# A change to a kernel

A Trainium2 kernel in raw Bass. Each change is traced through the code before it is run; then its result is given, and at the end why.

## The inputs

From the reference program:

~~~python
kernel_name = 'mk_conv_attn_hybrid_d2_conv_nhwc128_81caf2'
~~~

The reference program's inputs, by name, type and shape:

~~~text
x: float32 [2, 64, 64, 128]
L0_conv_W_in: float32 [512, 128]
L0_conv_conv_w: float32 [256, 1, 3, 3]
L0_conv_conv_b: float32 [256]
L0_conv_x_proj_w: float32 [4, 40, 256]
L0_conv_dt_proj_w: float32 [4, 256, 8]
L0_conv_dt_proj_b: float32 [4, 256]
L0_conv_A_logs: float32 [1024, 16]
L0_conv_Ds: float32 [1024]
L0_conv_ln_w: float32 [256]
L0_conv_ln_b: float32 [256]
L0_conv_W_out: float32 [128, 256]
L1_attn_W: float32 [384, 128]
L1_attn_b: float32 [384]
L1_ffn_sigma: float32 [16]
L1_ffn_phi: float32 [4096, 16]
L1_ffn_M_u: float32 [4, 3, 128, 128]
L1_ffn_M_phi_plus: float32 [4, 16, 128, 128]
L1_ffn_M_phi_minus: float32 [4, 16, 128, 128]
L1_ffn_log_weights: float32 [4]
L1_ffn_gumbel: float32 [4]
~~~

## The kernel

This version passes the check below. Parts that the changes do not touch are left out, as marked.

~~~python
from contextlib import ExitStack
import concourse.bass as bass
import numpy as np
from concourse import mybir
fp32 = mybir.dt.float32
fp32r = mybir.dt.float32r
ALU = mybir.AluOpType
ACT = mybir.ActivationFunctionType
ds = bass.ds
P = 128
NB, H, W, C = 2, 64, 64, 128
T = H * W
DI = 256
DT2 = DI // P
NK, NS, NR = 4, 16, 8
WIN = 16
L = 512
# ... lines 18 to 23 stand in the diff
    if order == 0:
        v = view[:, ds(group * 1024, 1024)].rearrange("p (w i j) -> p i w j", w=4, i=WIN)
        return v[:, half * 8:half * 8 + 8]
    v = view.rearrange("p (w x) -> p w x", w=4)[:, :, ds(group * 256, 256)]
    v = v.rearrange("p w (j i) -> p i w j", j=WIN)
    return v[:, half * 8:half * 8 + 8]
def start_counts(nc, semaphores):
    with nc.Block() as block:
        @block.sync
        def _(sp):
            for x in semaphores:
                for one in x if isinstance(x, list) else [x]:
                    sp.sem_inc(one, START)
def constants(nc, m, io):
    with ExitStack() as ctx:
        sb = lambda n, s, d=fp32: ctx.enter_context(nc.sbuf_tensor(n, s, d))
# ... lines 40 to 49 left out
        ps = [ctx.enter_context(nc.psum_tensor(f"wps{i}", [P, 512], fp32)) for i in range(8)]
# ... lines 51 to 149 left out
        def _(pe):
# ... lines 151 to 171 left out
            last.then_inc(multiplied, 1)
            for i in range(NK * DT2):
                last = pe.transpose(ps[2 + i // 4][0:NR, (i % 4) * P:(i % 4) * P + P], dtp[:, i, :], m.ident[:, :])
            last.then_inc(multiplied, 1)
# ... lines 176 to 182 stand in the diff
        w_conv = sb("w_conv_in", [P, 2, DT2, 9, P], fp32r)
# ... lines 184 to 192 stand in the diff
        block = ctx.enter_context(nc.Block())
        NG = H // WIN
        def rows(r):
            return x_ch[:, 2 * L * r:2 * L * r + 2 * L].rearrange("p (i j) -> p i j", j=W)
# ... lines 197 to 199 left out
        def _(sp):
            x_b = io["x"][ds(b, 1), :, :].rearrange("b (t p) c -> p (b t) c", p=P)
            for i in range(4):
                sp.dma_start(x_tok[:, 8 * i:8 * i + 8, :], x_b[:, 8 * i:8 * i + 8, :]).then_inc(s["x_in"][i], 16)
# ... lines 204 to 222 stand in the diff
        def _(pe):
            for c in range(NCH):
                if c % 2 == 0:
                    pe.wait_ge(s["x_in"][c // 2], START + b * 16 + 16)
                if c >= 2:
                    pe.wait_ge(s["x_ch"], START + b * NCH + (c - 1))
                for i in range(4):
                    last = pe.transpose(pt[c % 2][:, i * P:i * P + P], x_tok[:, 4 * c + i, :], m.ident[:, :])
                last.then_inc(s["x_t"], 1)
            pe.wait_ge(s["w_in"], START + b * 16 + 16)
            pe.wait_ge(s["gn"], START + b * 5 + 1)
# ... lines 234 to 240 stand in the diff
                        pe.wait_ge(s["gated"], START + b * 17 + g * 4 + (2 * half + t))
                        for tap in range(9):
                            di, dj = divmod(tap, 3)
# ... lines 244 to 257 stand in the diff
                act.wait_ge(s["x_t"], START + b * NCH + (c + 1))
                act.copy(x_ch[:, c * L:c * L + L], pt[c % 2][:, :]).then_inc(s["x_ch"], 1)
            act.wait_ge(s["gn"], START + b * 5 + 4)
            act.activation(dev[:, 3:4], dev[:, 2:3], ACT.Sqrt, bias=m.eps[:, 0:1]).then_inc(s["gn_sqrt"], 1)
            act.sem_inc(s["gated"], 1)
# ... lines 263 to 269 stand in the diff
                        src = pc[t][:, :].rearrange("p (i w j) -> p i w j", i=8, w=4)
                        act.activation(scan_order(m.s1[:, t, :], 0, g, half), src, ACT.Silu,
                                       bias=m.conv_b[:, t:t + 1])
                        act.activation(scan_order(m.s2[:, t, :], 1, g, half), src, ACT.Silu,
# ... lines 274 to 280 stand in the diff
            dve.memset(low[:, :, :].bitcast(fp32), 0.0).then_inc(s["padded"], 1)
            for c in range(NCH):
                dve.wait_ge(s["x_ch"], START + b * NCH + (c + 1))
                dve.bn_stats(stats[:, c, :], x_ch[:, c * L:c * L + L]).then_inc(s["stats"], 1)
            dve.wait_ge(s["stats"], START + b * NCH + NCH)
# ... lines 286 to 299 left out
            def centre(r):
                dve.tensor_scalar(rows(r), rows(r), dev[:, 5:6], dev[:, 4:5], ALU.subtract,
                                  ALU.mult).then_inc(s["centred"], 1)
            def keep_low(r):
                dve.wait_ge(s["high"], START + b * NG + (r + 1))
                dve.tensor_tensor(inner(low, r), rows(r), inner(high, r).bitcast(fp32),
                                  ALU.subtract).then_inc(s["normed"], 2 if r == NG - 1 else 1)
            centre(0)
            for r in range(NG):
# ... lines 309 to 318 stand in the diff
class Chunk:
    def __init__(self, b, k, i, place, parity, first=False, last=False):
        self.k, self.parity, self.first, self.last = k, parity, first, last
        self.g = b * (NK * NCH) + (i + k * NCH)
        self.q = b * (NK * NCH * NS) + (i * NS + k * NCH * NS)
        self.start = place == 0
        self.backward = k >= 2
        self.at = (i * -L + (NCH - 1) * L) if self.backward else i * L
def chunk_stream(eng, b, body):
    for k in range(NK):
        after = Chunk(b, k + 1, 0, 0, 0) if k + 1 < NK else None
        head = Chunk(b, k, 0, 0, 0, first=k == 0)
        tail = Chunk(b, k, NCH - 1, NCH - 1, 1, last=k == NK - 1)
        body(head, Chunk(b, k, 1, 1, 1))
        with eng.Fori(0, (NCH - 2) // 2) as j:
            odd, even = (Chunk(b, k, j * 2 + 1, 1, 1), Chunk(b, k, j * 2 + 2, 2, 0))
# ... lines 335 to 351 stand in the diff
        state = sb("state", [P, 4, DT2, L])
# ... lines 353 to 382 stand in the diff
                at = 2 * d * NB4 * P * P
                src = m.diag_dram[c.parity, at:at + 2 * NB4 * P * P].rearrange("(n p q) -> p n q", n=2 * NB4, p=P)
                sp.dma_start(diag[:, d % 2, :, :, :].rearrange("p n i q -> p (n i) q"), src).then_inc(
                    s[f"diag_in{d % 2}"], 16)
            def widen_c(c, group):
                if not (c.first and group < 2):
                    sp.wait_ge(s["read_out"], START + c.q + (4 * group - 4))
                rows = m.c_dram[c.parity, 4 * group:4 * group + 4, :].rearrange("n l -> (n l)").partition_broadcast(P)
                sp.dma_start(c_wide[:, group % 2, :, :].rearrange("p n l -> p (n l)"), rows).then_inc(
# ... lines 392 to 398 stand in the diff
                    load_diag(c, 1)
# ... lines 400 to 406 stand in the diff
                if nxt:
                    sp.wait_ge(s["c_stored"], START + nxt.g * 32 + 32)
                    load_diag(nxt, 0)
                    widen_c(nxt, 0)
                    load_diag(nxt, 1)
                    widen_c(nxt, 1)
# ... lines 413 to 449 stand in the diff
                elif n % 4 == 1:
                    pe.wait_ge(s[f"diag_in{n // 4 % 2}"], START + c.g * 32 + (16 * (n // 8) + 16))
                for t in range(DT2):
                    if not (c.first and n < 2):
# ... lines 454 to 461 left out
                    last.then_inc(s["driven"], 1)
            def sum_y(c, n):
                if n == 0:
                    pe.wait_ge(s["y_kept"], START + c.g)
                pe.wait_ge(s["read_out"], START + c.q + (n + 1))
# ... lines 467 to 471 left out
                last.then_inc(s["summed"], 1)
            def turn_y(c, t):
                if t == 0:
                    pe.wait_ge(s["y_kept"], START + c.g + 1)
                    pe.wait_ge(s["step_max"], START + c.g * 2 + (2 if c.last else 6 if c.following else 4))
                    pe.wait_ge(s["b_kept"], START + c.g + (1 if c.last else 2))
                else:
                    pe.wait_ge(s["y_added"], START + c.g * 2 + 1)
                for i in range(NB4):
                    last = pe.transpose(p_b[:, i * P:i * P + P], y_tok[:, i, t * P:t * P + P], m.ident[:, :])
# ... lines 482 to 493 stand in the diff
                    if not c.first and n in (6, 7):
# ... lines 495 to 508 stand in the diff
                    if n >= 3:
                        sum_y(c, n - 3)
                    elif not c.first:
                        sum_y(Before(c), NS + n - 3)
                if c.last:
                    sum_y(c, NS - 3)
                    sum_y(c, NS - 2)
                    sum_y(c, NS - 1)
                    turn_y(c, 0)
                    turn_y(c, 1)
# ... lines 519 to 550 stand in the diff
                    act.wait_ge(s["x_kept"], START + c.g * 2 + 2)
                if not (c.first and n < 2):
                    act.wait_ge(s["driven"], START + c.q * 2 + (2 * n - 2))
                for i in range(NB4):
                    last = act.activation(scaled[:, i, :], xu_tok[:, c.parity, i, :], ACT.Copy,
                                          scale=b_tok[:, c.parity, i, n:n + 1])
                last.then_inc(s["scaled"], 1)
            def decays(c, n, t):
                if n == 0:
                    act.wait_ge(s["step"], START + c.g + 1)
                if not (c.first and n < 2):
# ... lines 562 to 589 stand in the diff
                        decays(c, n, 1)
                    times_b(c, 2)
                for n in range(NS):
                    of, at = following(c, nxt, n + 2)
# ... lines 594 to 596 left out
                    of, at = following(c, nxt, n + 3)
                    if of and at % 2 == 0:
                        times_b(of, at)
# ... lines 600 to 619 stand in the diff
                    pool.wait_ge(s[f"c_in{n // 4 % 2}"], START + c.g * 32 + (16 * (n // 8) + 16))
                if not (c.first and n < 4):
                    pool.wait_ge(s["summed"], START + c.q + (n - 3))
                wide = c_wide[:, n // 4 % 2, n % 4, :].unsqueeze(1).broadcast_to([P, DT2, L])
                pool.tensor_tensor(read[:, n % 4, :, :], state[:, n % 4, :, :], wide,
                                   ALU.mult).then_inc(s["read_out"], 1)
                end = 0 if c.backward else L - 1
# ... lines 627 to 649 stand in the diff
                if t == 0:
                    if not (c.first and n < 4):
                        dve.wait_ge(s["read_out"], START + c.q + (n - 3))
                        dve.wait_ge(s["carried"], START + c.g * ODD + (n // 2 - 1))
                dve.tensor_tensor_scan(flip(state[:, n % 4, t, :], c), flip(decay[:, n % 2, t, :], c),
                                       flip(p_drive[:, n % 2, t, :], c), 0.0 if c.start else carry[:, n, t:t + 1],
                                       ALU.mult, ALU.add).then_inc(s["scanned"], 1)
# ... lines 657 to 663 stand in the diff
                    column = (c.at // W)
                    y = m.y[:, t, :].rearrange("p (h w) -> p w h", w=W)[:, ds(column, L // H), :]
                    p = p_b[:, :].rearrange("p (w h) -> p w h", h=H)
# ... lines 667 to 681 stand in the diff
                    add_y(c, 1)
            chunk_stream(dve, b, body)
class Before:
    def __init__(self, c):
        self.g, self.q, self.first = c.g + -1, c.q + -NS, False
        self.last, self.following = False, not c.last
        self.last = False
        self.k = c.k - 1 if c.start else c.k
        self.backward = self.k >= 2
        if c.start:
            self.at = 0 if self.backward else (NCH - 1) * L
        else:
            self.at = c.at + (L if self.backward else -L)
# ... lines 695 to 698 left out
def out_semaphores(nc, ctx):
    return {n: ctx.enter_context(nc.semaphore("o_" + n)) for n in OUT_SEMAPHORES}
def norm_and_project(nc, m, io, b):
    s = m.sem_c
    RING = 4
    with ExitStack() as ctx:
        sb = lambda n, sh, d=fp32: ctx.enter_context(nc.sbuf_tensor(n, sh, d))
        ps = lambda n, sh: ctx.enter_context(nc.psum_tensor(n, sh, fp32))
        gate = sb("gate_in", [P, 2, DT2, 2 * L])
# ... lines 708 to 720 left out
        def half(tile, c):
# ... lines 722 to 736 left out
        def _(pe):
# ... lines 738 to 752 left out
            def project(c):
                pe.wait_ge(s["gated"], START + n0 + (c + 1))
                if c >= 2:
                    pe.wait_ge(s["added"], START + n0 + (c - 1))
                for i in range(4):
                    for t in range(DT2):
                        last = pe.matmul(p_out[c % 2][:, i, :], work[:, c % RING, t, i * P:i * P + P], m.w_o[:, t, :],
                                         start=t == 0, stop=t == DT2 - 1)
                last.then_inc(s["product"], 1)
# ... lines 762 to 769 left out
        def _(act):
# ... lines 771 to 782 left out
            def affine(c):
                act.wait_ge(s["scaled"], START + n0 + (c + 1))
                for t in range(DT2):
                    last = act.activation(work[:, c % RING, t, :], centred[:, c % RING, t, :], ACT.Identity,
                                          bias=m.ln_b[:, t:t + 1], scale=m.ln_w[:, t:t + 1])
# ... lines 788 to 805 left out
        def _(dve):
# ... lines 807 to 813 left out
            def scale(c):
# ... lines 815 to 834 left out
NEAR = 256
VECTORS = 8
BASE, DIFF, NBLK = 16, 28, 42
GROUPS = [
# ... lines 839 to 846 left out
CHUNKS = (2, 3, 1, 0)
# ... lines 848 to 867 left out
def columns(name, vector, lag):
    at = BEGIN.get(name, 0)
# ... lines 870 to 876 left out
def attention_and_taps(nc, m, io, t_out_dram):
    NBLK = T // L
    with ExitStack() as ctx:
        sb = lambda n, sh, d=fp32: ctx.enter_context(nc.sbuf_tensor(n, sh, d))
        ps = lambda n, sh: ctx.enter_context(nc.psum_tensor(n, sh, fp32))
# ... lines 882 to 901 left out
        two = sb("taps_pairs", [P, 4, L])
# ... lines 903 to 972 left out
        def _(pe):
# ... lines 974 to 980 left out
            def project(j, w):
                for b in range(NB):
                    if w == 0:
                        pe.wait_ge(s["n_ch"], 2 * j + b + 1)
                        after(pe, "k", 2 * j)
                    else:
                        pe.wait_ge(s["qk_max"], 4 * j + b + 1)
                    pe.matmul(pq[b][:, :], m.w_attn[:, w, :], n_ch[:, b, :], start=True, stop=True).then_inc(s["qk_mm"], 1)
# ... lines 989 to 1000 left out
            def chunk(j, i):
# ... lines 1002 to 1118 left out
                    pool.tensor_tensor(two[:, m2, :], late_by(2 * m2), late_by(2 * m2 + 1), ALU.add).then_inc(f["summed"], 1)
                pool.tensor_copy(vec[:, 0, :], late_by(0)).then_inc(f["summed"], 1)
                pool.tensor_tensor(vec[:, 1, :], late_by(0), late_by(2), ALU.add).then_inc(f["summed"], 1)
                pool.tensor_tensor(vec[:, 2, :], late_by(0), late_by(4), ALU.add).then_inc(f["summed"], 1)
                pool.tensor_tensor(far[:, 0, :], late_by(4), late_by(6), ALU.add).then_inc(f["summed"], 1)
            def last_sums():
                pool.wait_ge(f["summed"], 8)
                pool.tensor_copy(vec[:, 4, :], two[:, 0, :]).then_inc(f["summed"], 1)
                pool.tensor_tensor(vec[:, 5, :], two[:, 0, :], two[:, 1, :], ALU.add).then_inc(f["summed"], 1)
                pool.tensor_tensor(vec[:, 6, :], two[:, 0, :], two[:, 2, :], ALU.add).then_inc(f["summed"], 1)
                pool.tensor_tensor(far[:, 1, :], two[:, 2, :], two[:, 3, :], ALU.add).then_inc(f["summed"], 1)
                pool.wait_ge(f["summed"], 12)
                pool.tensor_tensor(vec[:, 3, :], vec[:, 1, :], far[:, 0, :], ALU.add).then_inc(f["summed"], 1)
                pool.tensor_tensor(vec[:, 7, :], vec[:, 5, :], far[:, 1, :], ALU.add).then_inc(f["summed"], 1)
# ... lines 1133 to 1297 left out
def sources(nc, m):
    NT = T // P
    with ExitStack() as ctx:
        sb = lambda n, s, d=fp32: ctx.enter_context(nc.sbuf_tensor(n, s, d))
# ... lines 1302 to 1309 left out
        past = m.acc
        pt = [ctx.enter_context(nc.psum_tensor(f"upt{i}", [P, 512], fp32)) for i in range(4)]
# ... lines 1312 to 1378 left out
        def _(pe):
            for b in range(NB):
# ... lines 1381 to 1388 left out
                for i in range(8):
                    par, chunk = divmod(i, 4)
# ... lines 1391 to 1400 left out
def spectral(nc, m, io, out):
    with ExitStack() as keep:
# ... lines 1403 to 1405 left out
        m.taps_dram = nc.dram_tensor("taps_scratch", [VECTORS, 2, KF * 2, HALF + PAD], fp32, kind="Internal").ap()
# ... lines 1407 to 1422 left out
def filter_and_mix(nc, m, io):
    with ExitStack() as ctx:
        sb = lambda n, sh, d=fp32: ctx.enter_context(nc.sbuf_tensor(n, sh, d))
# ... lines 1426 to 1430 left out
        shared = blocks[:, 48:56, :].rearrange("p (r k) c -> p r k c", k=2)
# ... lines 1432 to 1452 left out
        def _(sp):
            def load(name, k):
                at, home = BEGIN.get(name, 0), HOME[name]
                view = window[home][:, :, 0:2 * WIDTH[home]].rearrange("p z (k w) -> p z k w", k=2)
                for v, low, top in RUNS[name]:
                    width = top - low + P + 1
                    for z in range(2):
                        rows = m.taps_dram[v, z][ds(k * 2, 2), :]
# ... lines 1461 to 1496 left out
        def _(pe):
# ... lines 1498 to 1505 left out
            def slot(n, i):
                g, source = divmod(i, 2)
                full, diagonal = GROUPS[g]
# ... lines 1509 to 1514 left out
                for j, (v, lag, blk) in enumerate(full):
                    if i in (16, 18) and v == 1:
                        half = "w" if i == 16 else "v"
# ... lines 1518 to 1574 left out
        def _(dve):
# ... lines 1576 to 1587 left out
            def scale_weights(n, k, kind):
                for r in range(1, FRACS):
                    dve.wait_ge(s["built"], START + n * 8 + (4 * kind + 1 + r))
                    weight = m.frac_filter[:, r, ds(k, 1)]
                    ins = dve.scalar_tensor_tensor(mix_now[:, kind, r, :], m_sum[:, r, :], weight,
# ... lines 1593 to 1616 left out
            def join(n, i):
# ... lines 1618 to 1621 left out
                to = filtered[:, (g - 6) // 2 % 2, source, :, g % 2 * NEAR:g % 2 * NEAR + NEAR]
# ... lines 1623 to 1638 left out
            def add(n, j):
                chunk = CHUNKS[j]
# ... lines 1641 to 1677 left out
def add_and_store(nc, m, out):
    with ExitStack() as ctx:
        sem = lambda n: ctx.enter_context(nc.semaphore("g_" + n))
        tokens = ctx.enter_context(nc.sbuf_tensor("tokens", [P, NB, T // 256, 2, C], fp32))
        bank = [ctx.enter_context(nc.psum_tensor(f"p_out{i}", [P, L], fp32)) for i in range(8)]
# ... lines 1683 to 1688 left out
        def rows(dram, b):
# ... lines 1690 to 1715 left out
        def _(dve):
            for n, (b, chunk, par) in enumerate(order):
# ... lines 1718 to 1721 left out
                dve.tensor_tensor(t, t, bank[n % 8][:, :].rearrange("p (t c) -> p t c", c=C), ALU.add).then_inc(added, 1)
def shifted_rows(rows, first, width):
    return bass.AP(tensor=rows.tensor, offset=rows.offset + first, ap=[[1, P], [HALF + PAD, 2], [1, width]])
# ... lines 1725 to 1734 left out
def program(nc, io, out):
# ... lines 1736 to 1738 left out
    with ExitStack() as ctx:
        sb = lambda n, s, d=fp32: ctx.enter_context(nc.sbuf_tensor(n, s, d))
        sem = lambda n: ctx.enter_context(nc.semaphore(n))
        m.gate_dram = nc.dram_tensor("gate_scratch", [NB, P, DT2, T], fp32, kind="Internal").ap()
        m.t_dram = nc.dram_tensor("token_scratch", [NB, T, C], fp32, kind="Internal").ap()
        m.t2_dram = nc.dram_tensor("attended_scratch", [NB, T, C], fp32, kind="Internal").ap()
        m.diag_dram = nc.dram_tensor("diag_scratch", [2, ODD * NB4 * P * P], fp32, kind="Internal").ap()
        m.c_dram = nc.dram_tensor("c_scratch", [2, NS, L], fp32, kind="Internal").ap()
        m.ident = sb("ident", [P, P])
# ... lines 1748 to 1751 left out
        with ExitStack() as layer0:
            sb0 = lambda n, s, d=fp32: layer0.enter_context(nc.sbuf_tensor(n, s, d))
# ... lines 1754 to 1765 left out
            m.ln_b = sb0("ln_b", [P, DT2])
            m.w_stored = layer0.enter_context(nc.semaphore("w_stored"))
            constants(nc, m, io)
# ... lines 1769 to 1774 stand in the diff
            m.sem_a["x_in"] = [layer0.enter_context(nc.semaphore(f"a_x_in{i}")) for i in range(4)]
            m.sem_a["gate_out"] = [layer0.enter_context(nc.semaphore(f"a_gate_out{i}")) for i in range(2)]
            m.sem_b = scan_semaphores(nc, layer0)
            m.sem_c = out_semaphores(nc, layer0)
            start_counts(nc, [*m.sem_a.values(), *m.sem_b.values(), *m.sem_c.values()])
# ... lines 1780 to 1797 left out
~~~

## The check

Each version is built for the chip and then run in the instruction-level simulator with its race detector on. The run must end, and the outputs must be finite and agree with the reference within bounds. A version can fail by a data race, a semaphore race, a deadlock, NaN or inf, wrong values, a read of memory that it has not written, or a refusal by the build. The simulator fills memory that was never written with NaN and refuses most reads of bytes that still belong to an earlier tile. The race detector takes semaphore waits and drains, with what follows from them, as order. Queue order serves between TensorE's matmuls and transposes, except in the row-tile case below; on another engine it does not order a compute instruction's write after an earlier compute instruction's read, whatever the distance. It also counts as data races, when nothing orders them, two engines on one PSUM bank and 32-partition quadrant, reads included; two matmuls from different row tiles of one tiling mode into one bank and quadrant; and two Pool instructions in which different Q7 cores both read or both write the same 16 partitions, the cores being counted from each operand's start partition. A wait on an engine's compute instruction covers its earlier compute instructions. Most reads of SBUF or PSUM bytes last written under another tensor's name are refused, padding included.

## Change 1, to the kernel above

~~~diff
--- before.py
+++ after.py
@@ -18,6 +18,7 @@
 NCH = T // L
 NB4 = L // P
 ODD = NS // 2
+XD = L
 START = 16
 B_ROW, C_ROW = 32, 64
 def scan_order(view, order, group, half):
@@ -176,7 +177,8 @@
 def convolution(nc, m, io, b):
     with ExitStack() as ctx:
         sb = lambda n, s, d=fp32: ctx.enter_context(nc.sbuf_tensor(n, s, d))
-        x_tok = sb("x_tok", [P, T // P, C])
+        x_tok = m.x_tok
+        prep, chunk = Preparation(m), Chunk(b, 0, 0, 0, 0, first=True)
         x_ch = sb("x_ch", [P, T])
         high = sb("padded_high", [P, H + 2, W + 2], fp32r)
         low = sb("padded_low", [P, H + 2, W + 2], fp32r)
@@ -184,9 +186,9 @@
         stats = sb("gn_stats", [P, NCH, 6])
         mv = sb("gn_mv", [P, 2])
         dev = sb("gn_dev", [P, 6])
-        gate = sb("gate_out", [P, 2, DT2, L])
+        gate = m.gate
         s = m.sem_a
-        pt = [ctx.enter_context(nc.psum_tensor(f"pt{i}", [P, L], fp32)) for i in range(2)]
+        pt = [m.p_prep, m.p_b]
         pg = ctx.enter_context(nc.psum_tensor("pg", [P, L], fp32))
         pc = [ctx.enter_context(nc.psum_tensor(f"pc{i}", [P, L], fp32)) for i in range(2)]
         pz = [ctx.enter_context(nc.psum_tensor(f"pz{i}", [P, L], fp32)) for i in range(2)]
@@ -204,19 +206,24 @@
             sp.wait_ge(m.w_stored, 48)
             sp.dma_start(w_conv[:, :, :, :, :].bitcast(fp32).rearrange("p w t a c -> p (w t a c)"),
                          m.w_conv_dram).then_inc(s["w_in"], 16)
-            with sp.Fori(0, NG) as g:
+            for g in range(NG):
                 for half in range(2):
                     sp.wait_ge(s["gated"], START + b * 17 + g * 4 + (2 * half + 3))
-                    sp.dma_start(m.gate_dram[ds(b, 1), :, :, ds(g * 1024 + half * L, L)].rearrange("b p t l -> (b p) t l"),
-                                 gate[:, half, :, :]).then_inc(s["gate_out"][half], 16)
+                    sp.dma_start(m.gate_dram[ds(b, 1), :, :, g * 1024 + half * L:g * 1024 + half * L + L].rearrange("b p t l -> (b p) t l"),
+                                 gate[half]).then_inc(s["gate_out"][half], 16)
+                if g == 1:
+                    prep.store_rows(sp, nc, chunk)
         @block.gpsimd
         def _(pool):
-            with pool.Fori(0, NG) as g:
+            for g in range(NG):
                 for t in range(DT2):
                     pool.wait_ge(s["gated"], START + b * 17 + g * 4 + (4 + t))
-                    piece = ds(g * 1024, 1024)
+                    piece = slice(g * 1024, g * 1024 + 1024)
                     pool.tensor_tensor(m.y[:, t, piece], m.s1[:, t, piece],
-                                       m.d_skip[:, 8 + t:9 + t].broadcast_to([P, 1024]), ALU.mult)
+                                       m.d_skip[:, 8 + t:9 + t].broadcast_to([P, 1024]),
+                                       ALU.mult).then_inc(m.sem_b["y_begun"], 1)
+                if g == 1:
+                    prep.step_times_u(pool, chunk)
             for half in range(2):
                 pool.wait_ge(s["gate_out"][half], START + b * 64 + 64)
         @block.tensor
@@ -234,7 +241,7 @@
             pe.matmul(pg[:, 0:1], m.group[:, :], mv[:, 0:1], start=True, stop=True).then_inc(s["gn_mm"], 1)
             pe.wait_ge(s["gn"], START + b * 5 + 3)
             pe.matmul(pg[:, 0:1], m.group[:, :], dev[:, 1:2], start=True, stop=True).then_inc(s["gn_mm"], 1)
-            with pe.Fori(0, NG) as g:
+            for g in range(NG):
                 pe.wait_ge(s["normed"], START + b * (NG + 1) + (g + 2))
                 for half in range(2):
                     for t in range(DT2):
@@ -244,14 +251,25 @@
                             for w, x in ((0, high), (0, low), (1, high)):
                                 last = pe.matmul(pc[t][:, :].rearrange("p (i j) -> p i j", j=W),
                                                  w_conv[:, w, t, tap, :],
-                                                 x[:, ds(g * WIN + (8 * half + di), 8), dj:dj + W],
+                                                 x[:, g * WIN + 8 * half + di:g * WIN + 8 * half + di + 8, dj:dj + W],
                                                  start=tap == 0 and w == 0 and x is high, stop=tap == 8 and w == 1)
                         last.then_inc(s["conv_mm"], 1)
                         for w, x in ((0, high), (0, low), (1, high)):
                             last = pe.matmul(pz[t][:, :].rearrange("p (i j) -> p i j", j=W), m.w_z[:, w, t, :],
-                                             x[:, ds(g * WIN + (8 * half + 1), 8), 1:1 + W],
+                                             x[:, g * WIN + 8 * half + 1:g * WIN + 8 * half + 9, 1:1 + W],
                                              start=w == 0 and x is high, stop=w == 1)
                         last.then_inc(s["gate_mm"], 1)
+                        unit = 4 * g + 2 * half + t
+                        if unit == 5:
+                            pe.wait_ge(s["gated"], START + b * 17 + 5)
+                            prep.project(pe, chunk)
+                        if unit == 6:
+                            prep.step_product(pe, chunk, 0)
+                            prep.step_product(pe, chunk, 1)
+                        if unit == 7:
+                            prep.turn_b(pe, chunk)
+                        if unit in (11, 12):
+                            prep.turn_x(pe, chunk, unit - 11)
         @block.scalar
         def _(act):
             for c in range(NCH):
@@ -263,7 +281,7 @@
             for r in range(NG):
                 act.wait_ge(s["centred"], START + b * NG + (r + 1))
                 act.copy(inner(high, r), rows(r)).then_inc(s["high"], 1)
-            with act.Fori(0, NG) as g:
+            for g in range(NG):
                 for half in range(2):
                     for t in range(DT2):
                         act.wait_ge(s["conv_mm"], START + b * 16 + g * 4 + (2 * half + t + 1))
@@ -274,7 +292,19 @@
                                        bias=m.conv_b[:, t:t + 1])
                         act.wait_ge(s["gate_mm"], START + b * 16 + g * 4 + (2 * half + t + 1))
                         act.wait_ge(s["gate_out"][half], START + b * 64 + g * 16)
-                        act.activation(gate[:, half, t, :], pz[t][:, :], ACT.Silu).then_inc(s["gated"], 1)
+                        act.activation(gate[half][:, t, :], pz[t][:, :], ACT.Silu).then_inc(s["gated"], 1)
+                        unit = 4 * g + 2 * half + t
+                        if unit == 5:
+                            prep.keep_projection(act, chunk)
+                        if unit == 6:
+                            prep.step_parts(act, chunk)
+                        if unit == 7:
+                            prep.keep_b(act, chunk)
+                            act.preload_act_table_set("natural_log_exp_and_others")
+                            prep.step_exp(act, chunk)
+                            prep.step_ln(act, chunk)
+                        if unit in (11, 12):
+                            prep.keep_x(act, chunk, unit - 11)
         @block.vector
         def _(dve):
             dve.memset(high[:, :, :].bitcast(fp32), 0.0).then_inc(s["padded"], 1)
@@ -309,10 +339,17 @@
                 if r + 1 < NG:
                     centre(r + 1)
                 keep_low(r)
+            for g in range(NG - 1):
+                for t in range(DT2):
+                    dve.wait_ge(s["gated"], START + b * 17 + g * 4 + (4 + t))
+                    dve.wait_ge(m.sem_b["y_begun"], START + b * 8 + (2 * g + t + 1))
+                    add_second(dve, m, g, t)
+                if g == 1:
+                    prep.finish_step(dve, chunk)
 SCAN_SEMAPHORES = [
     "projected", "xd_kept", "c_stored", "c_in0", "c_in1", "diag_in0", "diag_in1", "b_turned", "b_kept", "step_mm", "step_max",
     "step_abs", "step_exp", "step_ln", "step", "step_u", "x_turned", "x_kept", "scaled", "driven", "decay", "scanned", "carried",
-    "read_out", "summed", "y_kept", "y_turned", "y_added", "y_begun",
+    "read_out", "summed", "y_kept", "y_turned", "y_added", "y_begun", "y_whole",
 ]
 def scan_semaphores(nc, ctx):
     return {n: ctx.enter_context(nc.semaphore("s_" + n)) for n in SCAN_SEMAPHORES}
@@ -335,17 +372,124 @@
             body(odd, even)
             body(even, Chunk(b, k, j * 2 + 3, 3, 1))
         body(tail, after)
+def flip(ap, c):
+    return ap[:, ::-1] if c.backward else ap
+def u_of(m, c):
+    return (m.s1 if c.k % 2 == 0 else m.s2)[:, :, ds(c.at, L)]
+def add_second(dve, m, g, t):
+    y = m.y[:, t, :].rearrange("p (h w j) -> p w j h", w=4, j=WIN)
+    x = m.s2[:, t, :].rearrange("p (w j h) -> p w j h", w=4, j=WIN)
+    pieces = [(slice(4 * g, 4 * g + 4), slice(0, WIN * (g + 1)))]
+    if g:
+        pieces.append((slice(0, 4 * g), slice(WIN * g, WIN * (g + 1))))
+    for columns, rows in pieces:
+        last = dve.scalar_tensor_tensor(y[:, :, columns, rows], x[:, :, columns, rows], m.d_skip[:, 10 + t:11 + t],
+                                        y[:, :, columns, rows], ALU.mult, ALU.add)
+    return last
+class Preparation:
+    def __init__(self, m):
+        self.m, self.s = m, m.sem_b
+    def store_rows(self, sp, nc, c):
+        m, s = self.m, self.s
+        sp.wait_ge(s["xd_kept"], START + c.g + 1)
+        sp.dma_start(m.c_dram[c.parity], m.xd[C_ROW:C_ROW + NS, :]).then_inc(s["c_stored"], 16)
+        image = m.diag_dram[c.parity]
+        diagonals = bass.AP(tensor=image.tensor, offset=image.offset,
+                            ap=[[NB4 * P * P, ODD], [P * P, NB4], [P + 1, P]])
+        rows = m.xd[B_ROW + 1:B_ROW + NS:2, :].rearrange("n (i p) -> n i p", p=P)
+        with nc.allow_non_contiguous_dma(reason="one value to each place of a diagonal"):
+            sp.dma_start(diagonals, rows).then_inc(s["c_stored"], 16)
+    def project(self, pe, c):
+        m, s = self.m, self.s
+        pe.wait_ge(s["x_kept"], START + c.g * 2)
+        for t in range(DT2):
+            last = pe.matmul(m.p_prep[:, :], m.xproj[:, DT2 * c.k + t, :], u_of(m, c)[:, t, :],
+                             start=t == 0, stop=t == DT2 - 1)
+        last.then_inc(s["projected"], 1)
+    def step_product(self, pe, c, t):
+        m, s = self.m, self.s
+        if t == 0:
+            pe.wait_ge(s["xd_kept"], START + c.g + 1)
+        else:
+            pe.wait_ge(s["b_kept"], START + c.g)
+        pe.matmul((m.p_prep, m.p_b)[t][:, :], m.w_dt[0:NR, DT2 * c.k + t, :], m.xd[0:NR, :], start=True,
+                  stop=True).then_inc(s["step_mm"], 1)
+    def turn_b(self, pe, c):
+        m, s = self.m, self.s
+        pe.wait_ge(s["xd_kept"], START + c.g + 1)
+        pe.wait_ge(s["step_max"], START + c.g * 2 + 2)
+        pe.wait_ge(s["y_added"], START + (c.g * 2 + -2))
+        for i in range(NB4):
+            last = pe.transpose(m.p_b[:, i * P:i * P + P], m.xd[:, i * P:i * P + P], m.ident[:, :])
+        last.then_inc(s["b_turned"], 1)
+    def turn_x(self, pe, c, half):
+        m, s = self.m, self.s
+        if half == 0:
+            pe.wait_ge(s["step_u"], START + c.g + 1)
+        else:
+            pe.wait_ge(s["x_kept"], START + c.g * 2 + 1)
+        for i in range(2):
+            for t in range(DT2):
+                at = (2 * half + i) * P
+                last = pe.transpose(m.p_prep[:, i * DI + t * P:i * DI + t * P + P], m.softplus[:, t, at:at + P],
+                                    m.ident[:, :])
+        last.then_inc(s["x_turned"], 1)
+    def keep_projection(self, act, c):
+        m, s = self.m, self.s
+        act.wait_ge(s["projected"], START + c.g + 1)
+        act.wait_ge(s["step_mm"], START + c.g * 2)
+        act.wait_ge(s["b_turned"], START + c.g)
+        act.wait_ge(s["c_stored"], START + c.g * 32)
+        act.copy(m.xd[:, :], m.p_prep[:, :]).then_inc(s["xd_kept"], 1)
+    def keep_b(self, act, c):
+        m, s = self.m, self.s
+        act.wait_ge(s["b_turned"], START + c.g + 1)
+        rows = m.p_b[:, :].rearrange("p (i r) -> p i r", r=P)[:, :, B_ROW:B_ROW + NS]
+        act.copy(m.b_tok[:, c.parity, :, :], rows).then_inc(s["b_kept"], 1)
+    def step_parts(self, act, c):
+        m, s = self.m, self.s
+        if not c.first:
+            act.wait_ge(s["decay"], START + c.q * 2 + -2 * NS)
+        act.wait_ge(s["x_turned"], START + c.g * 2)
+        for t in range(DT2):
+            act.wait_ge(s["step_mm"], START + c.g * 2 + (t + 1))
+            bias = m.dt_b[:, DT2 * c.k + t:DT2 * c.k + t + 1]
+            bank = (m.p_prep, m.p_b)[t]
+            act.activation(m.softplus[:, t, :], bank[:, :], ACT.Abs, bias=bias).then_inc(s["step_abs"], 1)
+            act.activation(m.step[:, c.parity, t, :], bank[:, :], ACT.Relu, bias=bias).then_inc(s["step_max"], 1)
+    def step_exp(self, act, c):
+        m, s = self.m, self.s
+        act.wait_ge(s["step_abs"], START + c.g * 2 + 2)
+        act.activation(m.softplus[:, :, :], m.softplus[:, :, :], ACT.Exp, scale=-1.0).then_inc(s["step_exp"], 1)
+    def step_ln(self, act, c):
+        m, s = self.m, self.s
+        act.wait_ge(s["step_exp"], START + c.g + 1)
+        act.activation(m.softplus[:, :, :], m.softplus[:, :, :], ACT.Ln, bias=1.0).then_inc(s["step_ln"], 1)
+    def keep_x(self, act, c, half):
+        m, s = self.m, self.s
+        act.wait_ge(s["x_turned"], START + c.g * 2 + (half + 1))
+        if not c.first:
+            act.wait_ge(s["scaled"], START + c.g * ODD + -ODD)
+            act.wait_ge(s["driven"], START + c.q * 2 + -2 * NS)
+        act.copy(m.xu_tok[:, c.parity, 2 * half:2 * half + 2, :],
+                 m.p_prep[:, :].rearrange("p (i d) -> p i d", d=DI)).then_inc(s["x_kept"], 1)
+    def finish_step(self, dve, c):
+        m, s = self.m, self.s
+        dve.wait_ge(s["step_ln"], START + c.g + 1)
+        dve.tensor_tensor(m.step[:, c.parity, :, :], m.step[:, c.parity, :, :], m.softplus,
+                          ALU.add).then_inc(s["step"], 1)
+    def step_times_u(self, pool, c):
+        m, s = self.m, self.s
+        pool.wait_ge(s["step"], START + c.g + 1)
+        pool.tensor_tensor(m.softplus, m.step[:, c.parity, :, :], u_of(m, c), ALU.mult).then_inc(s["step_u"], 1)
 def scans(nc, m, b):
     s = m.sem_b
     with ExitStack() as ctx:
         sb = lambda n, sh, d=fp32: ctx.enter_context(nc.sbuf_tensor(n, sh, d))
         ps = lambda n, sh: ctx.enter_context(nc.psum_tensor(n, sh, fp32))
-        xd = sb("xd", [P, L])
-        b_tok = sb("b_tok", [P, 2, NB4, NS])
+        prep = Preparation(m)
+        xu_tok, step, b_tok, p_b = m.xu_tok, m.step, m.b_tok, m.p_b
         c_wide = sb("c_wide", [P, 2, 4, L])
-        step = sb("step", [P, 2, DT2, L])
-        shared = sb("shared", [P, DT2 * L])
-        xu_tok = sb("xu_tok", [P, 2, NB4, DI])
         scaled = sb("scaled_x", [P, NB4, DI])
         diag = sb("diag_b", [P, 2, 2, NB4, P])
         decay = sb("decay", [P, 2, DT2, L])
@@ -353,30 +497,13 @@
         read = sb("read", [P, 4, DT2, L])
         y_tok = sb("y_tok", [P, NB4, DI])
         carry = sb("carry", [P, NS, DT2])
-        p_prep = ps("p_prep", [P, L])
-        p_b = ps("p_b", [P, L])
         p_drive = ps("p_drive", [P, 2, DT2, L])
         p_y = ps("p_y", [P, NB4, DI])
-        softplus = shared[:, :].rearrange("p (t l) -> p t l", t=DT2)
-        step_u = shared[:, :].rearrange("p (t l) -> p t l", t=DT2)
         block = ctx.enter_context(nc.Block())
-        def u_of(c):
-            return (m.s1 if c.k % 2 == 0 else m.s2)[:, :, ds(c.at, L)]
-        def flip(ap, c):
-            return ap[:, ::-1] if c.backward else ap
         def following(c, nxt, n):
             return (c, n) if n < NS else (nxt, n - NS)
         @block.sync
         def _(sp):
-            def store_rows(c):
-                sp.wait_ge(s["xd_kept"], START + c.g + 1)
-                sp.dma_start(m.c_dram[c.parity], xd[C_ROW:C_ROW + NS, :]).then_inc(s["c_stored"], 16)
-                image = m.diag_dram[c.parity]
-                diagonals = bass.AP(tensor=image.tensor, offset=image.offset,
-                                    ap=[[NB4 * P * P, ODD], [P * P, NB4], [P + 1, P]])
-                rows = xd[B_ROW + 1:B_ROW + NS:2, :].rearrange("n (i p) -> n i p", p=P)
-                with nc.allow_non_contiguous_dma(reason="one value to each place of a diagonal"):
-                    sp.dma_start(diagonals, rows).then_inc(s["c_stored"], 16)
             def load_diag(c, d):
                 if not (c.first and d < 2):
                     sp.wait_ge(s["driven"], START + c.q * 2 + (8 * d - 8))
@@ -392,7 +519,6 @@
                     s[f"c_in{group % 2}"], 16)
             def body(c, nxt):
                 if c.first:
-                    store_rows(c)
                     sp.wait_ge(s["c_stored"], START + c.g * 32 + 32)
                     load_diag(c, 0)
                     widen_c(c, 0)
@@ -400,7 +526,7 @@
                     widen_c(c, 1)
                 load_diag(c, 2)
                 if nxt:
-                    store_rows(nxt)
+                    prep.store_rows(sp, nc, nxt)
                 widen_c(c, 2)
                 load_diag(c, 3)
                 widen_c(c, 3)
@@ -413,37 +539,6 @@
             chunk_stream(sp, b, body)
         @block.tensor
         def _(pe):
-            def project(c):
-                pe.wait_ge(s["x_kept"], START + c.g * 2)
-                for t in range(DT2):
-                    last = pe.matmul(p_prep[:, :], m.xproj[:, DT2 * c.k + t, :], u_of(c)[:, t, :],
-                                     start=t == 0, stop=t == DT2 - 1)
-                last.then_inc(s["projected"], 1)
-            def turn_b(c):
-                pe.wait_ge(s["xd_kept"], START + c.g + 1)
-                pe.wait_ge(s["step_max"], START + c.g * 2 + 2)
-                pe.wait_ge(s["y_added"], START + (c.g * 2 + -2))
-                for i in range(NB4):
-                    last = pe.transpose(p_b[:, i * P:i * P + P], xd[:, i * P:i * P + P], m.ident[:, :])
-                last.then_inc(s["b_turned"], 1)
-            def step_product(c, t):
-                if t == 0:
-                    pe.wait_ge(s["xd_kept"], START + c.g + 1)
-                else:
-                    pe.wait_ge(s["b_kept"], START + c.g)
-                pe.matmul((p_prep, p_b)[t][:, :], m.w_dt[0:NR, DT2 * c.k + t, :], xd[0:NR, :], start=True,
-                          stop=True).then_inc(s["step_mm"], 1)
-            def turn_x(c, half):
-                if half == 0:
-                    pe.wait_ge(s["step_u"], START + c.g + 1)
-                else:
-                    pe.wait_ge(s["x_kept"], START + c.g * 2 + 1)
-                for i in range(2):
-                    for t in range(DT2):
-                        at = (2 * half + i) * P
-                        last = pe.transpose(p_prep[:, i * DI + t * P:i * DI + t * P + P], step_u[:, t, at:at + P],
-                                            m.ident[:, :])
-                last.then_inc(s["x_turned"], 1)
             def drive(c, n):
                 if n % 2 == 0:
                     pe.wait_ge(s["scaled"], START + c.g * ODD + (n // 2 + 1))
@@ -482,12 +577,6 @@
                 last.then_inc(s["y_turned"], 1)
             def body(c, nxt):
                 if c.first:
-                    project(c)
-                    step_product(c, 0)
-                    step_product(c, 1)
-                    turn_b(c)
-                    turn_x(c, 0)
-                    turn_x(c, 1)
                     drive(c, 0)
                     drive(c, 1)
                 for n in range(NS):
@@ -495,14 +584,14 @@
                         turn_y(Before(c), n - 6)
                     if nxt:
                         if n == 0:
-                            project(nxt)
+                            prep.project(pe, nxt)
                         if n == 2:
-                            step_product(nxt, 0)
-                            step_product(nxt, 1)
+                            prep.step_product(pe, nxt, 0)
+                            prep.step_product(pe, nxt, 1)
                         if n == 9:
-                            turn_b(nxt)
+                            prep.turn_b(pe, nxt)
                         if n in (10, 11):
-                            turn_x(nxt, n - 10)
+                            prep.turn_x(pe, nxt, n - 10)
                     of, at = following(c, nxt, n + 2)
                     if of:
                         drive(of, at)
@@ -519,32 +608,6 @@
             chunk_stream(pe, b, body)
         @block.scalar
         def _(act):
-            def keep_projection(c):
-                act.wait_ge(s["projected"], START + c.g + 1)
-                act.wait_ge(s["step_mm"], START + c.g * 2)
-                act.wait_ge(s["b_turned"], START + c.g)
-                act.wait_ge(s["c_stored"], START + c.g * 32)
-                act.copy(xd[:, :], p_prep[:, :]).then_inc(s["xd_kept"], 1)
-            def keep_b(c):
-                act.wait_ge(s["b_turned"], START + c.g + 1)
-                rows = p_b[:, :].rearrange("p (i r) -> p i r", r=P)[:, :, B_ROW:B_ROW + NS]
-                act.copy(b_tok[:, c.parity, :, :], rows).then_inc(s["b_kept"], 1)
-            def step_parts(c):
-                if not c.first:
-                    act.wait_ge(s["decay"], START + c.q * 2 + -2 * NS)
-                act.wait_ge(s["x_turned"], START + c.g * 2)
-                for t in range(DT2):
-                    act.wait_ge(s["step_mm"], START + c.g * 2 + (t + 1))
-                    bias = m.dt_b[:, DT2 * c.k + t:DT2 * c.k + t + 1]
-                    bank = (p_prep, p_b)[t]
-                    act.activation(softplus[:, t, :], bank[:, :], ACT.Abs, bias=bias).then_inc(s["step_abs"], 1)
-                    act.activation(step[:, c.parity, t, :], bank[:, :], ACT.Relu, bias=bias).then_inc(s["step_max"], 1)
-            def step_exp(c):
-                act.wait_ge(s["step_abs"], START + c.g * 2 + 2)
-                act.activation(softplus[:, :, :], softplus[:, :, :], ACT.Exp, scale=-1.0).then_inc(s["step_exp"], 1)
-            def step_ln(c):
-                act.wait_ge(s["step_exp"], START + c.g + 1)
-                act.activation(softplus[:, :, :], softplus[:, :, :], ACT.Ln, bias=1.0).then_inc(s["step_ln"], 1)
             def times_b(c, n):
                 if n == 0:
                     act.wait_ge(s["b_kept"], START + c.g + 1)
@@ -562,28 +625,14 @@
                     act.wait_ge(s["scanned"], START + c.q * 2 + (2 * n - 4 + t + 1))
                 act.activation(decay[:, n % 2, t, :], step[:, c.parity, t, :], ACT.Exp,
                                scale=m.a_neg[:, DT2 * c.k + t, n:n + 1]).then_inc(s["decay"], 1)
-            def keep_x(c, half):
-                act.wait_ge(s["x_turned"], START + c.g * 2 + (half + 1))
-                if not c.first:
-                    act.wait_ge(s["scaled"], START + c.g * ODD + -ODD)
-                    act.wait_ge(s["driven"], START + c.q * 2 + -2 * NS)
-                act.copy(xu_tok[:, c.parity, 2 * half:2 * half + 2, :],
-                         p_prep[:, :].rearrange("p (i d) -> p i d", d=DI)).then_inc(s["x_kept"], 1)
             def keep_y(c):
                 act.wait_ge(s["summed"], START + c.q + NS)
                 act.wait_ge(s["y_turned"], START + c.g * 2)
                 act.copy(y_tok[:, :, :], p_y[:, :, :]).then_inc(s["y_kept"], 1)
             act.preload_act_table_set("natural_log_exp_and_others")
-            preparation = {1: keep_projection, 4: step_parts, 11: keep_b}
+            preparation = {1: prep.keep_projection, 4: prep.step_parts, 11: prep.keep_b}
             def body(c, nxt):
                 if c.first:
-                    keep_projection(c)
-                    step_parts(c)
-                    keep_b(c)
-                    step_exp(c)
-                    step_ln(c)
-                    keep_x(c, 0)
-                    keep_x(c, 1)
                     times_b(c, 0)
                     for n in range(2):
                         decays(c, n, 0)
@@ -600,20 +649,17 @@
                     if n == 3 and not c.first:
                         keep_y(Before(c))
                     if nxt and n in preparation:
-                        preparation[n](nxt)
+                        preparation[n](act, nxt)
                     if nxt and n == 6:
-                        step_exp(nxt)
-                        step_ln(nxt)
+                        prep.step_exp(act, nxt)
+                        prep.step_ln(act, nxt)
                     if nxt and n in (10, 12):
-                        keep_x(nxt, n // 2 - 5)
+                        prep.keep_x(act, nxt, n // 2 - 5)
                 if c.last:
                     keep_y(c)
             chunk_stream(act, b, body)
         @block.gpsimd
         def _(pool):
-            def step_times_u(c):
-                pool.wait_ge(s["step"], START + c.g + 1)
-                pool.tensor_tensor(step_u, step[:, c.parity, :, :], u_of(c), ALU.mult).then_inc(s["step_u"], 1)
             def times_c(c, n):
                 pool.wait_ge(s["scanned"], START + c.q * 2 + (2 * n + 2))
                 if n % 4 == 0:
@@ -627,23 +673,13 @@
                 if n % 2:
                     pool.tensor_copy(carry[:, n - 1:n + 1, :], state[:, n % 4 - 1:n % 4 + 1, :, end]).then_inc(s["carried"], 1)
             def body(c, nxt):
-                if c.first:
-                    step_times_u(c)
                 for n in range(NS):
                     times_c(c, n)
                     if nxt and n == 8:
-                        step_times_u(nxt)
+                        prep.step_times_u(pool, nxt)
             chunk_stream(pool, b, body)
         @block.vector
         def _(dve):
-            def begin_y(t):
-                y = m.y[:, t, :].rearrange("p (h w) -> p w h", w=W)
-                dve.scalar_tensor_tensor(y, m.s2[:, t, :].rearrange("p (w h) -> p w h", h=H), m.d_skip[:, 10 + t:11 + t], y,
-                                         ALU.mult, ALU.add).then_inc(s["y_begun"], 1)
-            def finish_step(c):
-                dve.wait_ge(s["step_ln"], START + c.g + 1)
-                dve.tensor_tensor(step[:, c.parity, :, :], step[:, c.parity, :, :], softplus,
-                                  ALU.add).then_inc(s["step"], 1)
             def scan(c, n, t):
                 dve.wait_ge(s["driven"], START + c.q * 2 + (2 * n + t + 1))
                 dve.wait_ge(s["decay"], START + c.q * 2 + (2 * n + t + 1))
@@ -657,7 +693,7 @@
             def add_y(c, t):
                 dve.wait_ge(s["y_turned"], START + c.g * 2 + (t + 1))
                 dve.wait_ge(s["y_added"], START + c.g * 2 + t)
-                dve.wait_ge(s["y_begun"], START + b * 2 + 2)
+                dve.wait_ge(s["y_whole"], START + b * 2 + 2)
                 if c.k % 2 == 0:
                     y, p = m.y[:, t, ds(c.at, L)], p_b[:, :]
                 else:
@@ -667,15 +703,14 @@
                 dve.tensor_tensor(y, y, p, ALU.add).then_inc(s["y_added"], 1)
             def body(c, nxt):
                 if c.first:
-                    begin_y(0)
-                    finish_step(c)
-                    begin_y(1)
+                    for t in range(DT2):
+                        add_second(dve, m, 3, t).then_inc(s["y_whole"], 1)
                 for n in range(NS):
                     scan(c, n, 0)
                     if n in (7, 9) and not c.first:
                         add_y(Before(c), n // 2 - 3)
                     if nxt and n == 8:
-                        finish_step(nxt)
+                        prep.finish_step(dve, nxt)
                     scan(c, n, 1)
                 if c.last:
                     add_y(c, 0)
@@ -1769,6 +1804,20 @@
             m.s1 = sb0("s1", [P, DT2, T])
             m.s2 = sb0("s2", [P, DT2, T])
             m.y = sb0("y", [P, DT2, T])
+            ready = sb0("chunk_ready", [P, XD + 2 * NB4 * NS + 10 * L])
+            m.x_tok = ready[:, 0:T // P * C].rearrange("p (t c) -> p t c", c=C)
+            parts, at = [], 0
+            for size in (XD, 4 * L, 2 * L, 4 * L, 2 * NB4 * NS):
+                parts.append(ready[:, at:at + size])
+                at += size
+            m.xd = parts[0]
+            m.step = parts[1].rearrange("p (r t l) -> p r t l", r=2, t=DT2)
+            m.softplus = parts[2].rearrange("p (t l) -> p t l", t=DT2)
+            m.xu_tok = parts[3].rearrange("p (r i d) -> p r i d", r=2, i=NB4)
+            m.b_tok = parts[4].rearrange("p (r i n) -> p r i n", r=2, i=NB4)
+            m.gate = [m.step[:, 1], m.xu_tok[:, 1].rearrange("p (t i) d -> p t (i d)", t=DT2)]
+            m.p_prep = layer0.enter_context(nc.psum_tensor("p_prep", [P, L], fp32))
+            m.p_b = layer0.enter_context(nc.psum_tensor("p_b", [P, L], fp32))
             names = ["x_ch", "x_t", "gn", "gn_mm", "gn_sqrt", "normed", "gated", "conv_mm", "gate_mm",
                      "padded", "stats", "centred", "high", "w_in"]
             m.sem_a = {n: layer0.enter_context(nc.semaphore("a_" + n)) for n in names}
~~~

### Trace

1. Hunks in order.
- `XD = L` is added.
- `convolution`: `x_tok`, `gate` and `pt` become views of `m.` storage, and the loops over g are unrolled. The preparation of chunk 0 is inserted on sp, pool, PE, ACT and DVE. `y_begun` is now incremented by Pool, and `add_second` runs for g = 0..2.
- `y_whole` is added.
- `flip`, `u_of`, `add_second` and `Preparation` move to module level.
- `scans`: local buffers, `p_prep` and `p_b` go. The `c.first` blocks lose their preparation, and DVE does g = 3.
- `program`: `chunk_ready` [P, 5760], `p_prep` and `p_b` are allocated in `layer0`.

2. Layout of `chunk_ready`, in fp32 columns: xd 0..511, step 512..2559 (parity 1 from 1536), softplus 2560..3583, xu_tok 3584..5631 (parity 1 from 4608), b_tok 5632..5759. The sum 512+2048+1024+2048+128 = 5760 equals `XD + 2 * NB4 * NS + 10 * L`. `x_tok` covers 0..4095. Gate 0 is 1536..2559 and gate 1 is 4608..5631. `"p (t i) d -> p t (i d)"` gives [P, 2, 512], contiguous. All bytes carry one tensor name, so no read crosses names.

3. Space. In `scans` the removed tensors are 2+0.5+8+4+8 = 22.5 KiB, the size of `chunk_ready` (23040 bytes). In `convolution` 16+8 KiB leave and 22.5 come. PSUM in `convolution`: p_prep, p_b, pg, 2 pc, 2 pz = 7 banks. `scans`: 2 + 4 (`p_drive`) + 2 (`p_y`) = 8. `constants` takes 8 banks before `p_prep` exists. `norm_and_project` now has six banks; its allocation is left out, so its total cannot be formed.

4. Does an overlay write meet a late read of `x_tok`? The first gate write, unit 0, waits on `gate_mm`, incremented by PE after all its transposes, so it is covered. xd is written after `projected`, later still on PE. softplus, step parity 0 and xu_tok follow further PE waits. Gate DMAs read parity 1 of step and xu_tok, while chunk 0 writes parity 0 only. `pool.wait_ge(s["gate_out"][half], START + b * 64 + 64)` ends those DMAs before the scans write parity 1.

5. Does the PE read s1 too early? `u_of(chunk)` is s1[:, :, 0:512], windows 0 and 1 of group 0, needing both halves and both t: units 0..3. `gated` has one extra `sem_inc`, so unit u done gives u+2. `pe.wait_ge(s["gated"], START + b * 17 + 5)` means unit 3 done. Closed.

6. PSUM hand-over. `pt[0]` is `p_prep`; its last ACT read is x_ch chunk 6, and all `x_ch` copies precede the statistics that lead to `normed`, which PE awaits. Project writes `p_prep`, ACT copies it (`xd_kept`), and step_product 0 waits `xd_kept`. step_product 1 writes `p_b`. `turn_b` waits `step_max` 2, so both Abs and Relu reads ended. `turn_x(0)` waits `step_u`, which follows `step`, `step_ln` and so the reads of `p_prep`. `turn_x(1)` waits `x_kept` +1.

7. Can it deadlock? ACT at unit 5 awaits `projected`, which PE issues after its unit 5, needing gated 5 (unit 3). PE unit 6 awaits `xd_kept` from ACT unit 5. ACT unit 6 awaits `step_mm` 1 and 2, both issued. PE unit 7 needs gated 7 (unit 5), then `step_max`. ACT unit 7 awaits `b_turned`, then Exp and Ln. DVE g=1,t=1 awaits gated 4+5 = 9 (unit 7), then `step_ln`, which follows on ACT. Pool awaits `step`, and PE unit 11 awaits `step_u`. No arrow returns to a later PE unit. At unit 12 ACT's `conv_mm` 13 is issued before `turn_x(1)`, and `x_kept` 1 came at ACT unit 11. Closed.

8. sp: at g=1 both gate DMAs are issued before `store_rows` waits `xd_kept`, from ACT unit 5. ACT group 2 needs gate_out 32, given by the DMAs of g=0,1. For b=1, `c.g` = 32 and `keep_projection` waits c_stored START+1024, the total of 32 chunks. In scans sp waits `c_stored` +32 before loading, so both DRAM images have landed. Where the diagonal image is zeroed is left out.

9. y. Pool writes piece g after gated 4g+4+t (unit 4g+2+t), which completes s1[t] of group g, and increments `y_begun` 8 times per b. DVE waits b*8+2g+t+1: values 1..6 for g = 0..2. g=3 runs in the next block, as the old `begin_y` did. `add_y` now waits `y_whole` b*2+2, raised twice. No wait still uses the old `y_begun` count.

10. Does `add_second` cover the old mapping? The old one joined y[h*64+w] with s2[w*64+h]. The new one joins y[h*64+w*16+j] with s2[w*1024+j*64+h], the same. g=0 takes j 0..3, h 0..15. g=1 takes j 4..7, h 0..31 and j 0..3, h 16..31. g=3 takes j 12..15, h 0..63 and j 0..11, h 48..63. Each place is taken once. Readiness: h < 16(g+1) is y below 1024(g+1), written by Pool. `scan_order` 1 writes w*1024+g*256+16j'+i', so offsets below 256(g+1) are ready, that is j < 4(g+1). Pool's next piece and ACT's next s2 columns are disjoint bytes, interleaved for s2. Successive DVE pieces share no element.

11. Are its operands legal? Each has the partition plus w, j, h: three free dims that do not merge (y steps 16, 1, 64). The old form had two. The Trainium skill's page on DVE scalar operands names a two-tensor layout of three 3-D patterns without an immediate; it does not give the limit for `scalar_tensor_tensor`, which also carries a scalar. This stays open as a build risk, with no printed line that refuses it.

12. DVE and Pool on softplus: `finish_step` reads it after `step_ln`; Pool overwrites it after `step`, which covers that read. step parity 0 is rewritten in place after ACT's Relu, covered by `step_ln`. In-place Exp and Ln have `step_abs` and `step_exp` waits. `keep_b` fills b_tok before `times_b`, which waits `b_kept` +1.

13. Tables: `preload_act_table_set` at unit 7 is followed by Silu at unit 8. The Trainium skill's ScalarE page says a function missing from the active set gives wrong results silently, but also that a pass of the back end puts a load before every activation needing one. With the loops unrolled the order is static. Closed on that.

14. Removed blocks: the `c.first` preparation leaves sp, PE, ACT, Pool and DVE together. Each of its increments (projected, xd_kept, step_mm 2, step_abs 2, step_max 2, b_turned, b_kept, step_exp, step_ln, step, step_u, x_turned 2, x_kept 2, c_stored 32) recurs once in `convolution`. So `nxt` counts hold, such as x_kept START+c.g*2 for chunk 1.

15. Weighing: counts, overlays, banks and mapping all close. The riskiest new access is DVE reading s2 and y while ACT and Pool still write later groups, closed by `dve.wait_ge(m.sem_b["y_begun"], START + b * 8 + (2 * g + t + 1))` and the `gated` wait. The remaining doubts are the three-free-dim operand and the unseen banks of `norm_and_project`. The forecast is a pass.

Verdict before the run: it passes the check (chance of passing: 66 in 100).

### Result

The version was refused by the build.

~~~text
AssertionError: scalar_tensor_tensor: in0 lowers to [[8192, 128], [1024, 4], [64, 4], [1, 16]], which has 3 free dimensions of more than one element; the compiler back end takes at most two besides the partition dimension (contiguous dimensions merge: slice or rearrange the operand so that they do, or issue one scalar_tensor_tensor per outer index) (the compiler back end: "ScalarTensorTensor instruction requires 2D or 3D inputs")
  line 1830, in program: convolution(nc, m, io, b)
  line 308, in convolution: @block.vector
  line 346, in _: add_second(dve, m, g, t)
  line 386, in add_second: last = dve.scalar_tensor_tensor(y[:, :, columns, rows], x[:, :, columns, rows], m.d_skip[:, 10 + t:11 + t],
~~~

## Trying a fix

Step 11 left this open: the message's [1024, 4], [64, 4], [1, 16] are its w, j and h of `x` at g = 0, and y's 16, 1, 64 merge no better. In `add_second`, the only such operation printed, each w needs its own instruction.

~~~diff
--- before.py
+++ after.py
@@ -384,6 +384,7 @@
         pieces.append((slice(0, 4 * g), slice(WIN * g, WIN * (g + 1))))
     for columns, rows in pieces:
-        last = dve.scalar_tensor_tensor(y[:, :, columns, rows], x[:, :, columns, rows], m.d_skip[:, 10 + t:11 + t],
-                                        y[:, :, columns, rows], ALU.mult, ALU.add)
+        for w in range(4):
+            last = dve.scalar_tensor_tensor(y[:, w, columns, rows], x[:, w, columns, rows], m.d_skip[:, 10 + t:11 + t],
+                                            y[:, w, columns, rows], ALU.mult, ALU.add)
     return last
 class Preparation:
~~~

Fixing w leaves j and h, two free dimensions in every operand. The four windows are disjoint and cover the old pieces, so no new hazard arises between them. `last` is still the final instruction, so `y_whole` still rises twice per b and covers the earlier ones. No space is added. What remains is what the refusal hid: the unseen banks and SBUF total of `norm_and_project`, and the new overlays and waits. A pass is likelier than not. Chance of passing: 77 in 100.

The patched version passed the check.

The pass confirms that two free dimensions per operand are accepted and that the refusal hid no second fault for the check; the patched version was not run on a chip. The patch cures the fault and keeps the early additions, at four instructions per piece. "The only such operation printed" holds only for operands of three free dimensions: `scale_weights` also issues a `scalar_tensor_tensor`. No other printed place needs mending.

## Why change 1 failed

The rule comes from the message: the compiler back end takes at most two free dimensions of more than one element in a `scalar_tensor_tensor` operand, counted after contiguous dimensions merge. Before the change, `begin_y` viewed y and s2 by w and h alone, so each operand kept to two. Splitting w into window and column to follow the groups added the third.

On a chip. The build refuses this version, so no program exists and nothing reaches a chip.

The trace in hindsight. Step 11 had the fault in hand: "three free dims that do not merge (y steps 16, 1, 64). The old form had two." It then left the point as a build risk "with no printed line that refuses it", and step 15 forecast a pass over it. What was assumed is that a limit not in view would not bind.

The Trainium skill's page on DVE scalar operands names `s3s3d3_tt` as three 3-D patterns with no immediate. `scalar_tensor_tensor` needs room for a scalar as well, so a tighter limit was plausible; the exact one came with the message. The code gave a sign too: the removed `begin_y` kept to two free dimensions, and the new form used three.

Step 11 quoted strides for y only, while the operand refused is in0, the s2 view. Its "do not merge" is false for that view in one piece: the first at g = 3 takes all 64 values of h, so j and h merge there, though y still has three free dimensions. The mapping of step 10 stands, and the patched version keeps it. The other doubt of step 15, the banks of `norm_and_project`, did not come true.

To carry over. When a change adds a `scalar_tensor_tensor` or gives one of its operands a new view, write out each operand's [step, count] pairs after merging; more than two free dimensions of more than one element is refused by the build.
